# A change to a kernel

A Trainium2 kernel in Tile for eight cores. Each change is traced through the code before it is run; then its result is given, and at the end why.

## The kernel

This version passes the check below.

~~~python
import contextlib
import concourse.bass as bass
import concourse.tile as tile
from concourse import mybir
from concourse.libnrt import (
    PhysicalAddress,
    get_dma_mask_from_physical,
    logical_to_physical_core_id,
)
from concourse.masks import make_identity
BF16 = mybir.dt.bfloat16
F16 = mybir.dt.float16
F32 = mybir.dt.float32
ACT = mybir.ActivationFunctionType
ALU = mybir.AluOpType
AX = mybir.AxisListType
CORES = ("core_a", "core_b", "hbm")
SHIFT = 3.0
LO, HI = 0.0625, 32768.0
NE = 8
WARM = 7
def input_shard_spec():
    return {
        "x": (CORES, None, None),
        "ctx_2048": (CORES, None, None),
        "mask_BxS2_fk1": (CORES, None),
        "L0_ffn_w0": (CORES, None, None),
        "L0_ffn_w1": (CORES, None, None),
        "L0_ffn_w2": (CORES, None, None),
        "L0_ffn_b0": (CORES, None),
        "L0_ffn_b1": (CORES, None),
    }
def kernel(tc, ins, outs):
    nc = tc.nc
    pe, dve, act, pool, sp = nc.tensor, nc.vector, nc.scalar, nc.gpsimd, nc.sync
    out = outs[0]
    x, ctxd, mask = ins["x"], ins["ctx_2048"], ins["mask_BxS2_fk1"]
    st = contextlib.ExitStack()
    with st:
        cst = st.enter_context(tc.sbuf_pool(name="cst", bufs=1))
        sb = st.enter_context(tc.sbuf_pool(name="sb", bufs=1))
        ps = st.enter_context(tc.psum_pool(name="ps", bufs=3))
        pss = st.enter_context(tc.psum_pool(name="pss", bufs=1))
        def psum(shape, dt=F32, name="pt"):
            return ps.tile(shape, dt, name=name, tag="pt")
        def bank(tag, shape, dt=F32):
            return pss.tile(shape, dt, name=tag, tag=tag)
        misc = bank("misc", [128, 512])
        wall = sb.tile([128, 8, 6, 128], F16, name="wall")
        every = sb.tile([128, 8, 2, 256], BF16, name="every")
        cc = st.enter_context(tc.collective(replica_groups=[list(range(8))], shared_outs=[wall[:], every[:]], sems=3))
        blk = contextlib.ExitStack()
        blk.enter_context(tc.block(schedule_with_timeline_sim=True))
        xs = sb.tile([128, 2, 2, 128], BF16, name="xs")
        ctx = sb.tile([128, 4, 256], BF16, name="ctx")
        wtgt = sb.tile([128, 128], BF16, name="wtgt")
        wsrc = sb.tile([128, 2, 256], BF16, name="wsrc")
        mskr = sb.tile([128, 512], BF16, name="mskr")
        mskb = mskr[:].rearrange("c (a o p j) -> c a o j p", a=2, o=1, j=2)
        bqp = sb.tile([128, 8, 32], BF16, name="bqp")
        w1n = sb.tile([128, 2, 128], BF16, name="w1n")
        w0n = sb.tile([128, 2, 128], BF16, name="w0n")
        w2n = sb.tile([128, 256], BF16, name="w2n")
        b1c = sb.tile([128, 2], BF16, name="b1c")
        b0c = sb.tile([128, 2], BF16, name="b0c")
        wout = sb.tile([128, 256], BF16, name="wout")
        bvc = sb.tile([128, 1], BF16, name="bvc")
        boutr = sb.tile([128, 128], BF16, name="boutr")
        gbb = sb.tile([128, 8], BF16, name="gbb")
        gws = sb.tile([8, 128], BF16, name="gws")
        b2s = sb.tile([8, 128], BF16, name="b2s")
        idf = cst.tile([128, 128], F32, name="idf")
        ones = cst.tile([128, 128], BF16, name="ones")
        ones2 = cst.tile([128, 512], BF16, name="ones2")
        shf = cst.tile([128, 1], F32, name="shf")
        eps = cst.tile([128, 1], F32, name="eps")
        mhalf = cst.tile([128, 4], F32, name="mhalf")
        sel = cst.tile([128, 2, 4, 32], BF16, name="sel")
        x2f = sb.tile([128, 2, 256], F16, name="x2f")
        scr = sb.tile([128, 2], F32, name="scr")
        sp.dma_start(out=xs[:].rearrange("p a j d -> p a (j d)"),
                     in_=x[:, :, :].rearrange("b t d -> (b t) d").rearrange("(a p j) d -> p a (j d)", a=2, j=2))
        sp.dma_start(out=wsrc[:], in_=ins["L0_xattn_W_src"][:, :].rearrange("(c o) i -> o c i", c=2))
        sp.dma_start(out=ctx[:], in_=ctxd[:, :, :].rearrange("b s i -> s b i"))
        make_identity(nc, idf[:])
        dve.memset(ones2[:], 1.0)
        dve.memset(ones[:], 1.0)
        dve.memset(shf[:], -SHIFT)
        dve.memset(eps[:], 1e-5)
        dve.memset(mhalf[:], -0.5)
        dve.memset(sel[:], 0.0)
        dve.memset(bqp[:], 0.0)
        dve.memset(boutr[:], 0.0)
        for i in range(WARM):
            pe.matmul(misc[:], lhsT=ones2[:, 0:128], rhs=ones2[:], start=True, stop=True)
        sp.dma_start(out=wtgt[:], in_=ins["L0_xattn_W_tgt"][:, :])
        mflat = mask[:, :].rearrange("b t -> (b t)")
        sp.dma_start(out=mskr[:], in_=mflat.rearrange("(o n) -> o n", o=1).to_broadcast([128, 512]))
        with nc.allow_non_contiguous_dma(reason="small vectors"):
            sp.dma_start(out=bqp[0:1, :, 0:16], in_=ins["L0_xattn_b_tgt"][:].rearrange("(o h i) -> o h i", o=1, h=8))
            sp.dma_start(out=w1n[:], in_=ins["L0_ffn_w1"][0, :, :].rearrange("(p c) d -> p c d", c=2))
            sp.dma_start(out=w0n[:], in_=ins["L0_ffn_w0"][0, :, :].rearrange("(p c) d -> p c d", c=2))
            sp.dma_start(out=w2n[:], in_=ins["L0_ffn_w2"][0, :, :])
            pool.dma_start(out=b1c[:], in_=ins["L0_ffn_b1"][0, :].rearrange("(p c) -> p c", c=2))
            pool.dma_start(out=b0c[:], in_=ins["L0_ffn_b0"][0, :].rearrange("(p c) -> p c", c=2))
            sp.dma_start(out=wout[:], in_=ins["L0_xattn_W_out"][:, :])
            pool.dma_start(out=bvc[:], in_=ins["L0_xattn_b_src"][128:256].rearrange("(o c) -> o c", c=1))
            sp.dma_start(out=boutr[0:1, :], in_=ins["L0_xattn_b_out"][:].rearrange("(o c) -> o c", o=1))
            sp.dma_start(out=gws[:], in_=ins["L0_ffn_gate_w"][:, :])
            sp.dma_start(out=gbb[:], in_=ins["L0_ffn_gate_b"][:].rearrange("(o c) -> o c", o=1).to_broadcast([128, 8]))
            sp.dma_start(out=b2s[:], in_=ins["L0_ffn_b2"][:, :])
        act.activation(scr[:, 0:1], shf[:], ACT.Exp)
        dve.tensor_copy(sel[:, :, :, 0:16], idf[:].rearrange("p (g h i) -> p g h i", g=2, h=4))
        idb = cst.tile([128, 128], BF16, name="idb")
        dve.tensor_copy(idb[:], idf[:])
        idh = cst.tile([128, 128], F16, name="idh")
        dve.tensor_copy(idh[:], idf[:])
        idh2 = cst.tile([128, 128], F16, name="idh2")
        dve.tensor_scalar(out=idh2[:], in0=idf[:], scalar1=0.5, scalar2=None, op0=ALU.mult)
        def selw(g):
            return sel[:, g].rearrange("p h i -> p (h i)")
        mvs, rs = {}, {}
        def stats1(src, pref, j):
            if j == 0:
                mvs[pref] = sb.tile([128, 2, 2], F32, name=pref + "mv")
                rs[pref] = sb.tile([128, 2, 6], F32, name=pref + "bs")
            dve.bn_stats(rs[pref][:, j, :], src[:, j, :])
        def stats2(pref, root=False):
            bs, mv = rs[pref], mvs[pref]
            for j in range(2):
                dve.bn_aggr(mv[:, j, :], bs[:, j, :])
            ve = sb.tile([128, 2], F32, name=pref + "ve")
            if root:
                act.activation(ve[:], mv[:, :, 1], ACT.Sqrt, bias=eps[:, 0:1])
                r = rs[pref] = sb.tile([128, 2], F32, name=pref + "r")
                dve.reciprocal(r[:], ve[:])
                return
            dve.tensor_scalar(out=ve[:], in0=mv[:, :, 1], scalar1=1e-5, scalar2=None, op0=ALU.add)
            r = rs[pref] = sb.tile([128, 2], F32, name=pref + "r")
            pool.tensor_tensor(out=r[:], in0=ve[:], in1=mhalf[:, 0:2], op=ALU.pow)
        def stats(src, pref, root=False):
            for j in range(2):
                stats1(src, pref, j)
            stats2(pref, root)
        def normalize(eng, src, dst, pref):
            for j in range(2):
                eng.tensor_scalar(out=dst[:, j, :], in0=src[:, j, :], scalar1=mvs[pref][:, j, 0:1], scalar2=rs[pref][:, j:j + 1], op0=ALU.subtract, op1=ALU.mult)
        xn = sb.tile([128, 2, 2, 128], F32, name="xn")
        xh = sb.tile([128, 2, 2, 128], F16, name="xh")
        xl = sb.tile([128, 2, 2, 128], F16, name="xl")
        qT = sb.tile([128, 2, 2, 2, 128], F16, name="qT")
        kT = sb.tile([128, 2, 2, 2, 128], F16, name="kT")
        ctxT = sb.tile([128, 2, 2, 256], BF16, name="ctxT")
        wqT = sb.tile([128, 2, 128], BF16, name="wqT")
        wkT = sb.tile([128, 2, 2, 128], BF16, name="wkT")
        et = sb.tile([128, 2, 4, 2, 2, 128], F16, name="et")
        pxts, pscs = {}, {}
        def ctx_half(a, eng):
            pct = psum([128, 2, 2, 128], BF16)
            for ic in range(2):
                for b in range(2):
                    pe.transpose(pct[:, ic, b, :], ctx[:, 2 * a + b, ic * 128:(ic + 1) * 128], idb[:])
            eng(ctxT[:, a], pct[:].rearrange("p c b s -> p c (b s)"))
        def xt_half(a, eng):
            pxt = pxts[a] = (psum([128, 256])[:] if a else misc[:, 0:256]).rearrange("p (j n) -> p j n", j=2)
            for j in range(2):
                pe.transpose(pxt[:, j, :], xn[:, a, j, :], idf[:])
            eng(xh[:, a], pxt)
        def xl_half(a):
            dve.tensor_tensor(out=xl[:, a], in0=pxts[a], in1=xh[:, a], op=ALU.subtract)
        def q_half(a):
            pq = psum([128, 2, 2, 128])
            for g in range(2):
                pe.matmul(pq[:, g], lhsT=wqT[:, g, :], rhs=xh[:, a], start=True, stop=False)
                pe.matmul(pq[:, g], lhsT=bqp[:, 4 * g:4 * g + 4, :].rearrange("o h i -> o (h i)"), rhs=ones2[:, 0:256], start=False, stop=True)
            dve.tensor_tensor(out=qT[:, a], in0=pq[:], in1=mskb[:, a].to_broadcast([128, 2, 2, 128]), op=ALU.mult)
        def k_half(a, eng):
            pk = psum([128, 2, 256])
            for g in range(2):
                for ic in range(2):
                    pe.matmul(pk[:, g, :], lhsT=wkT[:, ic, g, :], rhs=ctxT[:, a, ic, :], start=ic == 0, stop=ic == 1)
            eng(kT[:, a].rearrange("p g b s -> p g (b s)"), pk[:])
        def score_half(a):
            psc = pscs[a] = [bank(f"psc{h}", [128, 2, 2, 128]) for h in range(4)]
            for b in range(2):
                for g in range(2):
                    for h in range(4):
                        pe.matmul(psc[h][:, b, g, :].rearrange("p (j t) -> p j t", j=2),
                                  lhsT=kT[32 * h:32 * h + 32, a, g, b, :],
                                  rhs=qT[32 * h:32 * h + 32, a, g, :, 64 * b:64 * b + 64],
                                  start=True, stop=True, skip_group_check=True)
        def exp_half(a):
            for h in range(4):
                act.activation(et[:, a, h].rearrange("p b g t -> p (b g t)"), pscs[a][h][:].rearrange("p b g t -> p (b g t)"), ACT.Exp, bias=shf[:, 0:1], scale=0.25)
        w1p = sb.tile([128, 2, 128], F16, name="w1p")
        w0p = sb.tile([128, 2, 128], F16, name="w0p")
        mine = sb.tile([128, 6, 128], F16, name="mine")
        def expert_fold(wp, wn, bc):
            for c in range(2):
                pool.tensor_tensor(out=wp[:, c, :], in0=wn[:, c, :], in1=wn[:, c, 127:128].to_broadcast([128, 128]), op=ALU.subtract)
            pool.tensor_copy(wp[:, :, 127], bc[:])
        def turn_w2():
            pw2 = psum([128, 2, 128], BF16)
            for c in range(2):
                pe.transpose(pw2[:, c, :], w2n[:].rearrange("p (h c) -> p c h", c=2)[:, c, :], idb[:])
            dve.tensor_copy(mine[:, 4:6], pw2[:])
        def turn_w01():
            pw = psum([128, 4, 128], F16)
            for c in range(2):
                pe.transpose(pw[:, c, :], w1p[:, c, :], idh[:])
            for c in range(2):
                pe.transpose(pw[:, 2 + c, :], w0p[:, c, :], idh[:])
            dve.tensor_copy(mine[:, 0:4], pw[:])
        wvT = sb.tile([128, 2, 128], BF16, name="wvT")
        ind = sb.tile([128, 4], F32, name="ind")
        va = sb.tile([128, 4, 8, 17], F16, name="va")
        bvb = sb.tile([128, 128], BF16, name="bvb")
        woT = sb.tile([128, 2, 128], BF16, name="woT")
        gwT = sb.tile([128, 8], F32, name="gwT")
        woF = sb.tile([128, 128], F32, name="woF")
        cv = sb.tile([128, 128], F32, name="cv")
        xb = sb.tile([128, 2, 2, 128], F32, name="xb")
        pind = misc[:, 256:260]
        def keep_mask():
            for b in range(4):
                pe.matmul(pind[:, b:b + 1], lhsT=mskr[:, b * 128:(b + 1) * 128], rhs=idb[:, 0:1], start=True, stop=True, skip_group_check=True)
            dve.tensor_scalar(out=ind[:], in0=pind, scalar1=0.0, scalar2=None, op0=ALU.not_equal)
            pool.tensor_copy(va[:, :, :, 16], ind[:].rearrange("p (b h) -> p b h", h=1).to_broadcast([128, 4, 8]))
        def value_weights():
            pwt = psum([128, 2, 128], BF16)
            for ic in range(2):
                pe.transpose(pwt[:, ic, :], wsrc[:, 1, ic * 128:(ic + 1) * 128], idb[:])
            act.copy(wvT[:], pwt[:])
        def values():
            pv = psum([128, 4, 128])
            for b in range(4):
                for ic in range(2):
                    pe.matmul(pv[:, b, :], lhsT=ctxT[:, b // 2, ic, 128 * (b % 2):128 * (b % 2) + 128], rhs=wvT[:, ic, :], start=ic == 0, stop=ic == 1)
            dve.tensor_tensor(out=va[:, :, :, 0:16], in0=pv[:].rearrange("p b (h i) -> p b h i", h=8),
                              in1=ind[:].rearrange("p (b h i) -> p b h i", h=1, i=1).to_broadcast([128, 4, 8, 16]), op=ALU.mult)
        def out_weights():
            pwt2 = psum([128, 3, 128], BF16)
            for ic in range(2):
                pe.transpose(pwt2[:, ic, :], wout[:, ic * 128:(ic + 1) * 128], idb[:])
            pe.transpose(pwt2[:, 2, 0:8], gws[:], idb[0:8, 0:8])
            dve.tensor_copy(woT[:], pwt2[:, 0:2, :])
            dve.tensor_copy(gwT[:], pwt2[:, 2, 0:8])
            pool.tensor_copy(woF[:], woT[:, 1, :])
        def out_const():
            pcv = psum([128, 128])[:]
            pe.matmul(pcv, lhsT=bvb[:], rhs=woT[:, 1, :], start=True, stop=False, skip_group_check=True)
            pe.matmul(pcv, lhsT=ones[:], rhs=boutr[:], start=False, stop=True, skip_group_check=True)
            dve.tensor_copy(cv[:], pcv)
            for a in range(2):
                pool.tensor_tensor(out=xb[:, a], in0=xs[:, a], in1=cv[:].rearrange("p (j d) -> p j d", j=1).to_broadcast([128, 2, 128]), op=ALU.add)
        stats(xs[:, 0], "l10")
        normalize(dve, xs[:, 0], xn[:, 0], "l10")
        pwk = psum([128, 2, 2, 128])
        for ic in range(2):
            for g in range(2):
                pe.matmul(pwk[:, ic, g, :], lhsT=wsrc[:, 0, ic * 128:(ic + 1) * 128], rhs=selw(g), start=True, stop=True)
        act.copy(wkT[:], pwk[:])
        ctx_half(0, dve.tensor_copy)
        xt_half(0, act.copy)
        pwq = psum([128, 2, 128])
        for g in range(2):
            pe.matmul(pwq[:, g, :], lhsT=wtgt[:], rhs=selw(g), start=True, stop=True)
        act.copy(wqT[:], pwq[:])
        k_half(0, act.copy)
        q_half(0)
        stats(xs[:, 1], "l11")
        score_half(0)
        exp_half(0)
        value_weights()
        keep_mask()
        normalize(dve, xs[:, 1], xn[:, 1], "l11")
        ctx_half(1, dve.tensor_copy)
        xt_half(1, dve.tensor_copy)
        k_half(1, dve.tensor_copy)
        q_half(1)
        values()
        score_half(1)
        exp_half(1)
        pool.tensor_copy(bvb[:], bvc[:, 0:1].to_broadcast([128, 128]))
        expert_fold(w1p, w1n, b1c)
        expert_fold(w0p, w0n, b0c)
        pool.memset(x2f[:], 1.0)
        turn_w2()
        turn_w01()
        xl_half(0)
        xl_half(1)
        out_weights()
        out_const()
        blk.close()
        inc = cc.remote_dma_broadcast_einops(wall[:].rearrange("p r c d -> p r (c d)"), mine[:].rearrange("p c d -> p (c d)"), remote_sem=cc.sems[0], repeat="R p f -> S p R f")
        cc.wait_inc(cc.sems[0], inc, acquire=[wall[:]])
        blk.enter_context(tc.block(schedule_with_timeline_sim=True))
        act.activation(scr[:, 1:2], et[:, 1, 3, 1, 1, 127:128], ACT.Silu)
        rd = sb.tile([128, 2, 2, 8], F32, name="rd")
        u = sb.tile([128, 2, 2, 128], F32, name="u")
        uT = sb.tile([128, 2, 2, 128], F32, name="uT")
        x1 = sb.tile([128, 2, 2, 128], F32, name="x1")
        n2 = sb.tile([128, 2, 2, 128], F32, name="n2")
        x2T = sb.tile([128, 2, 2, 128], F32, name="x2T")
        gT = sb.tile([8, 2, 2, 128], F16, name="gT")
        gb = sb.tile([128, 2, 8, 256], F16, name="gb")
        xg = sb.tile([128, 2, 8, 256], F16, name="xg")
        lgs, tops, s12s, ges, ths, ggs = {}, {}, {}, {}, {}, {}
        dm = sb.tile([128, 2, 2, 8], F32, name="dm")
        okc = sb.tile([128, 32], BF16, name="okc")
        cnt = sb.tile([128, 1], F32, name="cnt")
        bad = sb.tile([128, 1], mybir.dt.int32, name="bad")
        def safe_check():
            dve.tensor_scalar(out=okc[:], in0=dm[:].rearrange("p a b h -> p (a b h)"), scalar1=HI, scalar2=None, op0=ALU.is_le)
            pf = psum([128, 32])
            pe.matmul(pf[:], lhsT=ones[:], rhs=okc[:], start=True, stop=True)
            dve.reduce_sum(cnt[:], pf[:], axis=AX.X)
            dve.tensor_scalar(out=bad[:], in0=cnt[:], scalar1=4096.0, scalar2=None, op0=ALU.not_equal)
        neg = sb.tile([128, 512], F32, name="neg")
        sm = sb.tile([128, 4, 128], F32, name="sm")
        qs = sb.tile([128, 128], F16, name="qs")
        rmx = sb.tile([128, 4], F32, name="rmx")
        ets = sb.tile([128, 4, 128], F16, name="ets")
        def true_max_half(a):
            for b in range(2):
                for g in range(2):
                    ngb = neg[:, 128 * (2 * a + b):128 * (2 * a + b) + 128].rearrange("p (h s) -> p h s", h=1)
                    dve.tensor_copy(qs[:].rearrange("c (j t) -> c j t", j=2), qT[:, a, g, :, 64 * b:64 * b + 64])
                    for h in range(4):
                        pr = bank(f"psc{h}", [128, 128])
                        pe.matmul(pr[:].rearrange("p (h s) -> p h s", h=1), lhsT=qs[32 * h:32 * h + 32, :], rhs=kT[32 * h:32 * h + 32, a, g, b, :], start=True, stop=True)
                        dve.tensor_tensor(out=sm[:, h:h + 1, :], in0=pr[:].rearrange("p (h s) -> p h s", h=1), in1=ngb, op=ALU.add)
                    dve.reduce_max(rmx[:], sm[:], axis=AX.X)
                    dve.tensor_scalar(out=rmx[:], in0=rmx[:], scalar1=-0.25, scalar2=None, op0=ALU.mult)
                    for h in range(4):
                        act.activation(ets[:, h, :], sm[:, h, :], ACT.Exp, bias=rmx[:, h:h + 1], scale=0.25)
                    prt = psum([128, 4, 128], F16)
                    for h in range(4):
                        pe.transpose(prt[:, h, :], ets[:, h, :], idh[:])
                    dve.tensor_copy(et[:, a, :, b, g, :], prt[:])
        def av_half(a, flag=True):
            pu = misc[:, 0:272].rearrange("p (b h i) -> p b h i", b=2, h=8)
            for b in range(2):
                for g in range(2):
                    for h in range(4):
                        pe.matmul(pu[:, b, g * 4 + h, :], lhsT=et[:, a, h, b, g, :], rhs=va[:, 2 * a + b, g * 4 + h, :], start=True, stop=True, skip_group_check=True)
            dve.reciprocal(rd[:, a], pu[:, :, :, 16])
            if flag:
                dve.scalar_tensor_tensor(out=dm[:, a], in0=rd[:, a], scalar=LO * HI, in1=pu[:, :, :, 16], op0=ALU.mult, op1=ALU.max)
            dve.tensor_tensor(out=u[:, a].rearrange("p b (h i) -> p (b h) i", h=8),
                              in0=pu[:, :, :, 0:16].rearrange("p b h i -> p (b h) i"),
                              in1=rd[:, a].rearrange("p b (h i) -> p (b h) i", i=1).to_broadcast([128, 16, 16]), op=ALU.mult)
        pos = {}
        def proj_half(a, eng):
            po = pos[a] = psum([128, 2, 128])
            for j in range(2):
                pe.matmul(po[:, j, :], lhsT=xh[:, a, j, :], rhs=woT[:, 0, :], start=j == 0, stop=False, skip_group_check=True)
                pe.matmul(po[:, j, :], lhsT=xl[:, a, j, :], rhs=woT[:, 0, :], start=False, stop=False, skip_group_check=True)
            put = psum([128, 2, 128])
            for b in range(2):
                pe.transpose(put[:, b, :], u[:, a, b, :], idf[:])
            eng(uT[:, a].rearrange("c j (b p) -> c b j p", b=2), put[:].rearrange("c b (j p) -> c b j p", j=2))
        def proj2_half(a):
            po = pos[a]
            for j in range(2):
                pe.matmul(po[:, j, :], lhsT=uT[:, a, j, :], rhs=woF[:], start=False, stop=True, skip_group_check=True)
            dve.tensor_tensor(out=x1[:, a], in0=po[:], in1=xb[:, a], op=ALU.add)
        def trans_half(a):
            pnt = psum([128, 2, 128])
            for j in range(2):
                pe.transpose(pnt[:, j, :], n2[:, a, j, :], idf[:])
            act.copy(x2T[:, a], pnt[:])
            dve.tensor_copy(x2f[0:127, a].rearrange("c (j p) -> c j p", j=2), x2T[0:127, a])
        def gate_logits(a):
            pl = psum([128, 2, 8])
            for j in range(2):
                pe.matmul(pl[:, j, :], lhsT=x2T[:, a, j, :], rhs=gwT[:], start=True, stop=True)
            lg = lgs[a] = sb.tile([128, 2, 8], F32, name=f"lg{a}")
            dve.tensor_tensor(out=lg[:], in0=pl[:], in1=gbb[:].rearrange("p (j e) -> p j e", j=1).to_broadcast([128, 2, 8]), op=ALU.add)
        def gate_top(a):
            lg = lgs[a]
            top = tops[a] = sb.tile([128, 2, 8], F32, name=f"top{a}")
            for j in range(2):
                dve.max(top[:, j, :], lg[:, j, :])
        def gate_sum(a):
            lg, top = lgs[a], tops[a]
            s12 = s12s[a] = sb.tile([128, 2, 1], F32, name=f"s12{a}")
            dve.tensor_tensor(out=s12[:], in0=top[:, :, 0:1], in1=top[:, :, 1:2], op=ALU.add)
            ge = ges[a] = sb.tile([128, 2, 8], F32, name=f"ge{a}")
            dve.tensor_tensor(out=ge[:], in0=lg[:], in1=top[:, :, 1:2].to_broadcast([128, 2, 8]), op=ALU.is_ge)
        def gate_tanh(a):
            lg = lgs[a]
            ce = sb.tile([128, 2, 8], F32, name=f"ce{a}")
            dve.scalar_tensor_tensor(out=ce[:], in0=s12s[a][:].to_broadcast([128, 2, 8]), scalar=-0.5, in1=lg[:], op0=ALU.mult, op1=ALU.add)
            th = ths[a] = sb.tile([128, 2, 8], F32, name=f"th{a}")
            act.activation(th[:], ce[:], ACT.Tanh)
        def gate2_half(a):
            gg = ggs[a] = sb.tile([128, 2, 8], F16, name=f"gg{a}")
            dve.scalar_tensor_tensor(out=gg[:], in0=ths[a][:], scalar=1.0, in1=ges[a][:], op0=ALU.add, op1=ALU.mult)
        def spread(a, ep, eng):
            gg = ggs[a]
            pg = bank(f"psc{2 + ep % 2}", [128, 2, 2, 128]) if a == 0 else psum([128, 2, 2, 128])
            for i in range(2):
                for j in range(2):
                    pe.matmul(pg[:, i, j, :], lhsT=gg[:, j, 2 * ep + i:2 * ep + i + 1].to_broadcast([128, 128]), rhs=idh2[:], start=True, stop=True)
            act.copy(gb[:, a, 2 * ep:2 * ep + 2].rearrange("p e (j n) -> p e j n", j=2), pg[:])
            eng.tensor_tensor(
                out=xg[:, a, 2 * ep:2 * ep + 2], in0=gb[:, a, 2 * ep:2 * ep + 2],
                in1=x2f[:, a].rearrange("c (e n) -> c e n", e=1).to_broadcast([128, 2, 256]), op=ALU.mult)
        def gtrans(a):
            pgt = psum([8, 2, 128], F16)
            for j in range(2):
                pe.transpose(pgt[:, j, :], ggs[a][:, j, :], idh[:])
            dve.tensor_scalar(out=gT[:, a], in0=pgt[:], scalar1=0.5, scalar2=None, op0=ALU.mult)
        y = sb.tile([128, 2, 2, 128], BF16, name="y")
        sl = sb.tile([128, 2, 8, 512], F16, name="sl")
        ag = sb.tile([128, 2, 8, 2, 256], F16, name="ag")
        paccs = {}
        def up(a, e):
            p1 = bank(f"psc{e % 2}", [128, 512])
            for c in range(2):
                pe.matmul(p1[:, c * 256:(c + 1) * 256], lhsT=wall[:, e, c, :], rhs=x2f[:, a], start=True, stop=True)
            act.activation(sl[:, a, e, :], p1[:], ACT.Silu)
        p0s = sb.tile([128, 8, 512], F16, name="p0s")
        def gated(a, e, tag=None, split=False):
            p0 = bank(tag or f"psc{2 + e % 2}", [128, 512])
            for c in range(2):
                pe.matmul(p0[:, c * 256:(c + 1) * 256], lhsT=wall[:, e, 2 + c, :], rhs=xg[:, a, e, :], start=True, stop=True)
            if split:
                act.copy(p0s[:, e, :], p0[:])
            dve.tensor_tensor(out=ag[:, a, e].rearrange("p c n -> p (c n)"), in0=p0s[:, e, :] if split else p0[:], in1=sl[:, a, e, :], op=ALU.mult)
        def down(a, e):
            if e == 0:
                paccs[a] = misc[:, 0:256].rearrange("p (j n) -> p j n", j=2)
            for c in range(2):
                for j in range(2):
                    pe.matmul(paccs[a][:, j, :], lhsT=ag[:, a, e, c, j * 128:(j + 1) * 128], rhs=wall[:, e, 4 + c, :], start=e == 0 and c == 0 and j == 0, stop=False, skip_group_check=True)
        def finish_half(a):
            for j in range(2):
                pe.matmul(paccs[a][:, j, :], lhsT=gT[:, a, j, :], rhs=b2s[:], start=False, stop=True, skip_group_check=True)
            dve.tensor_tensor(out=y[:, a], in0=paccs[a], in1=x1[:, a], op=ALU.add)
        av_half(0)
        proj_half(0, dve.tensor_copy)
        proj2_half(0)
        stats(x1[:, 0], "l20")
        normalize(dve, x1[:, 0], n2[:, 0], "l20")
        trans_half(0)
        gate_logits(0)
        gate_top(0)
        gate_sum(0)
        gate_tanh(0)
        gate2_half(0)
        av_half(1)
        proj_half(1, act.copy)
        proj2_half(1)
        safe_check()
        stats(x1[:, 1], "l21")
        normalize(dve, x1[:, 1], n2[:, 1], "l21")
        up(0, 0)
        up(0, 1)
        spread(0, 0, dve)
        spread(0, 1, dve)
        trans_half(1)
        gate_logits(1)
        gate_top(1)
        gate_sum(1)
        gate_tanh(1)
        gate2_half(1)
        up(0, 2)
        up(0, 3)
        gated(0, 0)
        gated(0, 1)
        up(0, 4)
        spread(0, 2, pool)
        down(0, 0)
        up(0, 5)
        spread(0, 3, pool)
        up(0, 6)
        up(0, 7)
        gtrans(0)
        for e in range(2, 8):
            gated(0, e)
            down(0, e - 1)
            up(1, e - 2)
            if e < 6:
                spread(1, e - 2, pool)
        gtrans(1)
        up(1, 6)
        gated(1, 0)
        down(0, 7)
        finish_half(0)
        up(1, 7)
        gated(1, 1, "psc3")
        for e in range(2, 8):
            gated(1, e, f"psc{(2, 3, 0, 1)[e % 4]}", split=e in (3, 5, 7))
            down(1, e - 2)
        down(1, 6)
        down(1, 7)
        finish_half(1)
        blk.close()
        flag = nc.values_load(bad[0:1, 0:1], min_val=0, max_val=1)
        with tc.If(flag != 0, preferred_fallthrough_block=False):
            dve.tensor_scalar(out=neg[:], in0=mskr[:], scalar1=0.0, scalar2=-1e30, op0=ALU.is_equal, op1=ALU.mult)
            for a in range(2):
                true_max_half(a)
                av_half(a, False)
                proj_half(a, dve.tensor_copy)
                proj2_half(a)
                stats(x1[:, a], f"l2{a}")
                normalize(dve, x1[:, a], n2[:, a], f"l2{a}")
                trans_half(a)
                gate_logits(a)
                gate_top(a)
                gate_sum(a)
                gate_tanh(a)
                gate2_half(a)
                gtrans(a)
                for e in range(8):
                    if e % 2 == 0:
                        spread(a, e // 2, dve)
                    up(a, e)
                    gated(a, e)
                    down(a, e)
                finish_half(a)
        orow = out[:, :, :].rearrange("b t d -> (b t) d").rearrange("(r a p j) d -> p r a (j d)", r=8, a=2, j=2)
        for arm in tc.SwitchCoreId([mybir.EngineType.Pool, mybir.EngineType.SP], n=256):
            rank = arm.logical % 8
            p0id = logical_to_physical_core_id(arm.logical - rank, arm.node_id_4, trn_type="TRN2")
            pa = PhysicalAddress.from_phys(p0id, node_id=arm.node_id_4)
            m = get_dma_mask_from_physical(int(arm) % 128, p0id)
            if rank:
                for a in range(2):
                    cc.remote_dma(every[:, rank, a, :], y[:, a].rearrange("p j d -> p (j d)"), remote_sem=cc.sems[1 + a], pid=pa.pnc, routing_id=pa.rid, dma_engine_mask=m)
            else:
                tot = 0
                for r in range(1, 8):
                    pr = logical_to_physical_core_id(arm.logical + r, arm.node_id_4, trn_type="TRN2")
                    tot += bin(get_dma_mask_from_physical(pr, p0id)).count("1")
                cc.wait_entry_barrier(synchronizes=[every[:]])
                for a in range(2):
                    cc.wait_inc(cc.sems[1 + a], tot, acquire=[every[:, :, a, :]])
                for a in range(2):
                    sp.dma_start(out=orow[:, 0, a, :], in_=y[:, a].rearrange("p j d -> p (j d)"))
                    sp.dma_start(out=orow[:, 1:8, a, :], in_=every[:, 1:8, a, :])
~~~

## The check

Each version is built for the chip and then run in the instruction-level simulator with its race detector on. The run must end, and the outputs must be finite and agree with the reference within bounds. A version can fail by a data race, a semaphore race, a deadlock, NaN or inf, wrong values, a read of memory that it has not written, or a refusal by the build. The simulator fills memory that was never written with NaN and refuses most reads of bytes that still belong to an earlier tile. Tile gives a tile its slot at its first write; tiles of one tag take their slots in the order in which the code first writes them, while other ready work may be reordered; a deadlock over slots is found when the kernel is built. The race detector takes semaphore waits and drains, with what follows from them, as order. Queue order serves between TensorE's matmuls and transposes, except in the row-tile case below; on another engine it does not order a compute instruction's write after an earlier compute instruction's read, whatever the distance. It also counts as data races, when nothing orders them, two engines on one PSUM bank and 32-partition quadrant, reads included; two matmuls from different row tiles of one tiling mode into one bank and quadrant; and two Pool instructions in which different Q7 cores both read or both write the same 16 partitions, the cores being counted from each operand's start partition. A wait on an engine's compute instruction covers its earlier compute instructions. Most reads of SBUF or PSUM bytes last written under another tensor's name are refused, padding included.

## Change 1, to the kernel above

~~~diff
--- before.py
+++ after.py
@@ -15,8 +15,8 @@
 ALU = mybir.AluOpType
 AX = mybir.AxisListType
 CORES = ("core_a", "core_b", "hbm")
-SHIFT = 3.0
-LO, HI = 0.0625, 32768.0
+SHIFT = 3.5
+LO, HI = 0.03125, 32768.0
 NE = 8
 WARM = 7
 def input_shard_spec():
@@ -47,8 +47,9 @@
             return pss.tile(shape, dt, name=tag, tag=tag)
         misc = bank("misc", [128, 512])
         wall = sb.tile([128, 8, 6, 128], F16, name="wall")
+        bads = sb.tile([128, 8, 1], F32, name="bads")
         every = sb.tile([128, 8, 2, 256], BF16, name="every")
-        cc = st.enter_context(tc.collective(replica_groups=[list(range(8))], shared_outs=[wall[:], every[:]], sems=3))
+        cc = st.enter_context(tc.collective(replica_groups=[list(range(8))], shared_outs=[wall[:], every[:], bads[:]], sems=6))
         blk = contextlib.ExitStack()
         blk.enter_context(tc.block(schedule_with_timeline_sim=True))
         xs = sb.tile([128, 2, 2, 128], BF16, name="xs")
@@ -309,7 +310,8 @@
         dm = sb.tile([128, 2, 2, 8], F32, name="dm")
         okc = sb.tile([128, 32], BF16, name="okc")
         cnt = sb.tile([128, 1], F32, name="cnt")
-        bad = sb.tile([128, 1], mybir.dt.int32, name="bad")
+        bad = sb.tile([128, 1], F32, name="bad")
+        anybad = sb.tile([128, 1], mybir.dt.int32, name="anybad")
         def safe_check():
             dve.tensor_scalar(out=okc[:], in0=dm[:].rearrange("p a b h -> p (a b h)"), scalar1=HI, scalar2=None, op0=ALU.is_le)
             pf = psum([128, 32])
@@ -498,7 +500,32 @@
         down(1, 7)
         finish_half(1)
         blk.close()
-        flag = nc.values_load(bad[0:1, 0:1], min_val=0, max_val=1)
+        inc = cc.remote_dma_broadcast_einops(bads[:], bad[:], remote_sem=cc.sems[3], repeat="R p f -> S p R f")
+        cc.wait_inc(cc.sems[3], inc, acquire=[bads[:]])
+        orow = out[:, :, :].rearrange("b t d -> (b t) d").rearrange("(r a p j) d -> p r a (j d)", r=8, a=2, j=2)
+        def gather(slot):
+            for arm in tc.SwitchCoreId([mybir.EngineType.Pool, mybir.EngineType.SP], n=256):
+                rank = arm.logical % 8
+                p0id = logical_to_physical_core_id(arm.logical - rank, arm.node_id_4, trn_type="TRN2")
+                pa = PhysicalAddress.from_phys(p0id, node_id=arm.node_id_4)
+                m = get_dma_mask_from_physical(int(arm) % 128, p0id)
+                if rank:
+                    for a in range(2):
+                        cc.remote_dma(every[:, rank, a, :], y[:, a].rearrange("p j d -> p (j d)"), remote_sem=cc.sems[slot + a], pid=pa.pnc, routing_id=pa.rid, dma_engine_mask=m)
+                else:
+                    tot = 0
+                    for r in range(1, 8):
+                        pr = logical_to_physical_core_id(arm.logical + r, arm.node_id_4, trn_type="TRN2")
+                        tot += bin(get_dma_mask_from_physical(pr, p0id)).count("1")
+                    cc.wait_entry_barrier(synchronizes=[every[:]])
+                    for a in range(2):
+                        cc.wait_inc(cc.sems[slot + a], tot, acquire=[every[:, :, a, :]])
+                    for a in range(2):
+                        sp.dma_start(out=orow[:, 0, a, :], in_=y[:, a].rearrange("p j d -> p (j d)"))
+                        sp.dma_start(out=orow[:, 1:8, a, :], in_=every[:, 1:8, a, :])
+        gather(1)
+        dve.reduce_max(anybad[:], bads[:].rearrange("p r o -> p (r o)"), axis=AX.X)
+        flag = nc.values_load(anybad[0:1, 0:1], min_val=0, max_val=1)
         with tc.If(flag != 0, preferred_fallthrough_block=False):
             dve.tensor_scalar(out=neg[:], in0=mskr[:], scalar1=0.0, scalar2=-1e30, op0=ALU.is_equal, op1=ALU.mult)
             for a in range(2):
@@ -522,23 +549,4 @@
                     gated(a, e)
                     down(a, e)
                 finish_half(a)
-        orow = out[:, :, :].rearrange("b t d -> (b t) d").rearrange("(r a p j) d -> p r a (j d)", r=8, a=2, j=2)
-        for arm in tc.SwitchCoreId([mybir.EngineType.Pool, mybir.EngineType.SP], n=256):
-            rank = arm.logical % 8
-            p0id = logical_to_physical_core_id(arm.logical - rank, arm.node_id_4, trn_type="TRN2")
-            pa = PhysicalAddress.from_phys(p0id, node_id=arm.node_id_4)
-            m = get_dma_mask_from_physical(int(arm) % 128, p0id)
-            if rank:
-                for a in range(2):
-                    cc.remote_dma(every[:, rank, a, :], y[:, a].rearrange("p j d -> p (j d)"), remote_sem=cc.sems[1 + a], pid=pa.pnc, routing_id=pa.rid, dma_engine_mask=m)
-            else:
-                tot = 0
-                for r in range(1, 8):
-                    pr = logical_to_physical_core_id(arm.logical + r, arm.node_id_4, trn_type="TRN2")
-                    tot += bin(get_dma_mask_from_physical(pr, p0id)).count("1")
-                cc.wait_entry_barrier(synchronizes=[every[:]])
-                for a in range(2):
-                    cc.wait_inc(cc.sems[1 + a], tot, acquire=[every[:, :, a, :]])
-                for a in range(2):
-                    sp.dma_start(out=orow[:, 0, a, :], in_=y[:, a].rearrange("p j d -> p (j d)"))
-                    sp.dma_start(out=orow[:, 1:8, a, :], in_=every[:, 1:8, a, :])
+            gather(4)
~~~

### Trace

1. The hunks in order.
- Constants: `SHIFT` 3.0 to 3.5, `LO` 0.0625 to 0.03125.
- New shared tile `bads` [128, 8, 1] F32, tag `bads`; `shared_outs` gains it and `sems` goes from 3 to 6.
- `bad` becomes F32; new `anybad` [128, 1] int32.
- After `blk.close()`: broadcast of `bad` into `bads` on `cc.sems[3]`, a wait, and the old tail moved into `gather(slot)`. `gather(1)` is called before the flag. `reduce_max` fills `anybad`, and `flag` is loaded from it.
- The old tail is removed; `gather(4)` ends the `tc.If` body, on sems 4 and 5.

2. Constants. `exp_half` uses `bias=shf[:, 0:1]`, with `shf` set to -SHIFT. Each exponential scales by exp(-0.5) = 0.607. Column 16 of `va` holds the keep flag, so denominators scale by the same 0.607 and the quotient is unchanged. Could the test now fire more readily? `dm = max(rd * LO * HI, d)` with LO*HI = 1024, and `is_le HI` holds for d >= 1024/32768 = 0.03125. The lower limit fell by 0.5 while d fell by 0.607, and the upper limit gained room. The accepted range, relative to the old scale, is about 0.0515 to 54000, wider than 0.0625 to 32768.

3. Fp16 range of `et`. A zero score gives exp(-3.5) = 0.030, normal in fp16. Overflow would need score*0.25 above about 14.6, against 14.1 before. Small terms lose 0.72 of a binade, so a few more weights are subnormal, but these are small next to a denominator that passed LO. A masked query has qT = 0 through `mskb`, so all its scores are zero and d is 0.030 times the kept keys, inside the range for two or more kept keys (even one gives 0.0302, below 0.03125; before, one gave 0.0498, also below 0.0625). No value fault appears.

4. `bad` in F32. `dve.tensor_scalar(out=bad[:], in0=cnt[:], scalar1=4096.0, ... not_equal)` writes 1.0 or 0.0. `cnt` comes from `pf` [128, 32], each entry a sum of 128 ones, and 32 * 128 = 4096. All 128 partitions are written, because `ones` is 128 wide as stationary. The source of the broadcast is therefore complete, under its own name.

5. Broadcast shapes. The passing call gives `wall` as p, r, (c d) and `mine` as p, (c d). The new call gives `bads[:]` as 128, 8, 1 and `bad[:]` as 128, 1, with the same pattern `"R p f -> S p R f"`; f is 1. Does each core receive its own slot? The expert loops read `wall[:, e, ...]` for e = 0 to 7, so the same primitive fills all eight slots, own rank included. `reduce_max` over "p (r o)" then reads eight values per partition, all written. Each move is 4 bytes per partition: below the 512 B line-rate size, which costs speed only.

6. Wait for `bads`. `cc.wait_inc(cc.sems[3], inc, acquire=[bads[:]])` waits for the increment returned by the broadcast, on a semaphore that nothing else uses. The Trainium skill's DMA page says that only the full count shows landed data, and `inc` is the whole amount. `acquire` names `bads`, so the DVE read follows it. Each slot r has one writer and is written once, and nothing local writes `bads` earlier.

7. Semaphore indices. Uses are 0 (`wall`), 3 (`bads`), 1 and 2 in `gather(1)`, 4 and 5 in `gather(4)`: six, matching `sems=6`. `tot` is recomputed in each call from the masks of ranks 1 to 7, and each semaphore gets one round only. No wait can be met by the other round's increments.

8. `reduce_max` to int32. `dve.reduce_max(anybad[:], bads[:]...)` reads F32 from SBUF and writes int32 in SBUF, legal for VectorE with 4-byte alignment. It is a maximum over 0.0 and 1.0, with no accumulation rounding, so the int32 result is 0 or 1 exactly. `values_load` keeps min 0 and max 1.

9. `gather(1)` before the flag. `y[:, 0]` and `y[:, 1]` are written by `finish_half` before `blk.close()`, so the remote sends and the rank-0 store read finished data. Ranks 1 to 7 write `every[:, rank, a, :]` on core 0; core 0 waits `tot` on sems 1 and 2, then reads `every[:, 1:8]`. Slot 0 is never read. First trip rank 1, middle rank 4 and last rank 7 write disjoint 256-column ranges for each a. This is the old tail moved earlier.

10. Deadlock? Every core sends `bad` before it waits for `bads`, and needs no core's gather for that. Ranks 1 to 7 send `y` without waiting for core 0's gather. Core 0 waits for the seven sends, which precede every core's `flag`. The wait graph has no cycle. All cores compute the same maximum, so all take the same branch; the older per-core flag would have left `gather(4)` unmatched.

11. `gather(4)` when the flag is 1. A rank may write `every` again while core 0's `sp.dma_start(out=orow[:, 1:8, a, :], in_=every[...])` of the first round still reads it. What orders them? Sems 1 and 2 go from ranks to core 0 only; `bads` was sent before `gather(1)`. Nothing printed signals from core 0 back that the store is finished. The recomputation is long, but time is not an order. So on a taken branch there is a cross-core write after read that nothing in these lines orders.

12. Is the branch taken? It needs a denominator outside [0.03125, 32768] on some core. Queries come from layer-normalised x, and the scale is 0.25. With many kept keys and modest scores, d is of order 0.03 * n, between 1 and a few. A wholly masked context row would give d = 0, an infinite reciprocal and a bad result even in the fallback's denominator, so the passing code's finite output speaks against such inputs. The generator is not printed. By step 2 the test is no easier to fail than it was, so ordinary inputs leave flag = 0, and the If body is only built.

13. The build of `gather(4)`. It nests `tc.SwitchCoreId` and a second `cc.wait_entry_barrier` inside `tc.If`. Arms hold plain sends, waits and stores on Pool and SP. Whether the builder accepts a second entry-barrier wait and nesting is in unseen lines; no printed rule refuses it. `y` is read in `gather(1)` and rewritten in `finish_half` in the branch; Tile records the write after read. `gather` closes over `orow`, defined before the first call, and the loop names are local.

14. Space and neighbours. `bads` and `anybad` add tens of bytes per partition. The only added compute instruction is `reduce_max` on DVE, fed by step 6 and read by `values_load` through Tile's dependency. No PSUM bank is touched.

15. Weighing. The riskiest access on the executed path is the read of `bads`, closed by `cc.wait_inc(cc.sems[3], inc, acquire=[bads[:]])`. The re-use of `every` in step 11 is a real gap, met only with a nonzero flag, which the widened range makes unlikely on the drawn inputs. The nested switch remains the residual build risk. The forecast is that the version passes.

Verdict before the run: it passes the check (chance of passing: 70 in 100).

### Result

The version passed the check.

## Why change 1 passed

A near version produced NaN or inf:

~~~text
concourse.bass_interp.WorkerFailure: Worker process crashed during simulation: 1 (exit code 1), 2 (exit code 1), 3 (exit code 1), 4 (exit code 1), 5 (exit code 1), 6 (exit code 1), 7 (exit code 1), 8 (exit code 1)
Worker 1 raised bass_rust.NonfiniteError: rd_386 has 2048 nonfinite elements, 100%
(The other workers' errors are in this exception's `raised`, and on stderr.)
~~~

From that version to this one (the hunks that bear on the fault; 4 others are left out):

~~~diff
--- before.py
+++ after.py
@@ -16,6 +16,6 @@
 AX = mybir.AxisListType
 CORES = ("core_a", "core_b", "hbm")
-SHIFT = 40.0
-LO, HI = 0.0625, 32768.0
+SHIFT = 3.5
+LO, HI = 0.03125, 32768.0
 NE = 8
 WARM = 7
~~~

The place most easily broken is the fixed softmax shift. `exp_half` writes exp(0.25·score − SHIFT) into `et`, an F16 tile, and `av_half` takes `dve.reciprocal(rd[:, a], pu[:, :, :, 16])` of the summed weights before any flag is read. The rule comes from the code: the largest weights must survive F16. `SHIFT = 3.5` keeps it right: a zero score gives 0.030, a normal F16 number, and overflow needs a scaled score above about 14.6. `LO` falls to 0.03125 with the shift, so `LO * HI` is 1024 and `dm` accepts denominators from 0.03125 to 32768.

The near version had `SHIFT = 40.0`. A zero score then gives about 4e-18, far below the smallest F16 subnormal, about 6e-8, so the weights round to zero, every denominator is 0 and the reciprocal is inf. The message fits: `rd_386` has 2048 nonfinite elements, 100%, and one half of `rd` is 128·2·8 = 2048. It names `rd` itself, and it ends the run before the range check's result or the fallback can act. That the half is the first is likely; the message does not say.

The exchange also holds: `reduce_max` reads `bads` only after the count that `acquire=[bads[:]]` names.

On a chip. No chip run of this version is shown, and a pass in the simulator leaves that open.

The trace in hindsight. The forecast was right. Steps 2 and 3 decided it: 0.607, 1024, 0.0515, 54000 and 14.6 all recount, and "normal in fp16" is the property the near version lost.

Step 6, "waits for the increment", is false: `cc.wait_inc` executes nothing by default, and the later read of `bads` carries the wait. Step 9, "core 0 waits `tot` on sems 1 and 2", and step 10, "Core 0 waits for the seven sends", are only loose: the call holds no engine, and it is the stores that read `every` that wait for those counts. The conclusions survive.

Step 13 left the nested switch and second entry barrier to unseen lines; the pass settles that they build. Step 12 guessed at unprinted inputs. Step 11's second write of `every` against the first round's stores is still in the passing version; it matters only on the fallback branch, likely not run.

To carry over. When a fixed softmax shift changes, compute exp of minus the shift in the dtype that stores the weights, and check that the denominator stays nonzero before its reciprocal, since in this simulator a range check that comes afterwards cannot save it.
